# A change to a kernel

A Trainium2 kernel in raw Bass. Each change is traced through the code before it is run; then its result is given, and at the end why.

## The inputs

From the reference program:

~~~python
kernel_name = 'mk_early_fusion_d4_tok_img256_r4_555438'
~~~

The reference program's inputs, by name, type and shape:

~~~text
x: float32 [4, 1, 128, 512]
txt: float32 [4, 512, 64]
L0_tok_W: float32 [64, 64]
L0_tok_b: float32 [64]
L0_tok_pos_embed: float32 [1, 1024, 64]
L0_attn_Wq: float32 [64, 64]
L0_attn_bq: float32 [64]
L0_attn_Wk: float32 [64, 64]
L0_attn_bk: float32 [64]
L0_attn_Wv: float32 [64, 64]
L0_attn_bv: float32 [64]
L0_ffn_Wr: float32 [64, 8]
L0_ffn_br: float32 [8]
L0_ffn_W1: float32 [8, 64, 128]
L0_ffn_b1: float32 [8, 128]
L0_ffn_W2: float32 [8, 128, 64]
L0_ffn_b2: float32 [8, 64]
L0_ffn_gamma: float32 [64]
L0_ffn_beta: float32 [64]
L1_attn_w_qkv: float32 [192, 64]
L1_attn_b_qkv: float32 [192]
L1_attn_w_proj: float32 [64, 64]
L1_attn_b_proj: float32 [64]
L1_ffn_route_id: int32 [64]
L1_ffn_Wi: float32 [128, 64]
L1_ffn_bi: float32 [128]
L1_ffn_Wr: float32 [2, 16, 128, 128]
L1_ffn_br: float32 [2, 16, 128]
L1_ffn_Ws: float32 [2, 1, 128, 128]
L1_ffn_bs: float32 [2, 1, 128]
L1_ffn_Wo: float32 [64, 128]
L1_ffn_bo: float32 [64]
L2_attn_W: float32 [64, 64]
L2_attn_b: float32 [64]
L2_ffn_router_w: float32 [32, 64]
L2_ffn_router_b: float32 [32]
L2_ffn_W1: float32 [32, 64, 16]
L2_ffn_b1: float32 [32, 16]
L2_ffn_W2: float32 [32, 16, 64]
L2_ffn_b2: float32 [32, 64]
L3_attn_ln_gamma: float32 [64]
L3_attn_ln_beta: float32 [64]
L3_attn_Wq: float32 [64, 64]
L3_attn_bq: float32 [64]
L3_attn_Wk: float32 [64, 64]
L3_attn_bk: float32 [64]
L3_attn_Wv: float32 [64, 64]
L3_attn_bv: float32 [64]
L3_attn_Wpos: float32 [64, 64]
L3_attn_u_bias: float32 [4, 16]
L3_attn_v_bias: float32 [4, 16]
L3_attn_Wout: float32 [64, 64]
L3_attn_bout: float32 [64]
L3_ffn_ln1_w: float32 [64]
L3_ffn_ln2_w: float32 [64]
L3_ffn_wq: float32 [64, 64]
L3_ffn_wk: float32 [32, 64]
L3_ffn_wv: float32 [32, 64]
L3_ffn_wo: float32 [64, 64]
L3_ffn_router_w: float32 [8, 64]
L3_ffn_w1: float32 [8, 170, 64]
L3_ffn_w2: float32 [8, 64, 170]
L3_ffn_w3: float32 [8, 170, 64]
~~~

## The kernel

This version passes the check below. Parts that the changes do not touch are left out, as marked.

~~~python
import concourse.bass as bass
from concourse import mybir
from contextlib import ExitStack
import numpy as np
# ... lines 5 to 10 stand in the diff
B, D, P = 4, 64, 128
NP_, NT = 1024, 512
S = NP_ + NT
T = S // P
TP = NP_ // P
NB = S // 512
# ... lines 17 to 22 left out
HEADS, DH = 4, 16
E3, HC3 = 8, 85
TOPK = 64
# ... lines 26 to 28 left out
NEG = -4e30
# ... lines 30 to 32 left out
SIGNALS = {
# ... lines 34 to 58 left out
    "attn3a": {"queries_alone": 24, "probs_ready": 24, "pt_by_act": 48, "scores_ready": 24, "side_ready": 24,
        "pt_psum": 72, "ctx_ready": 24, "vec_step": 48, "side_read": 24, "max_ready": 24, "pt_by_vec": 24,
        "ctx_copied": 24},
    "rel3b": {"pool_step": 6, "rot_used": 6, "qv_ready": 6, "content_ready": 6, "q_psum": 6, "k_psum": 6,
        "rot_psum": 6, "k_copied": 6, "rot_ready": 6},
# ... lines 64 to 80 stand in the diff
        ("wr0", 65, E0), ("w1_0", 65, E0 * F0), ("w2_0", P, E0 * D), ("b2_0", P, E0 * D), ("gamma0", P, D), ("beta0", P, D),
        ("q1", 65, D), ("k1", 65, D), ("v1", 65, D), ("proj1", 65, D),
        ("wi1", 65, HID1), ("ws1", P, 2 * HID1), ("bs1", P, 2), ("wo1", P, D), ("bo1", P, D),
        ("w2a", 65, D), ("rw2", 65, E2), ("w1_2", P, C2 * P), ("w2_2", P, C2 * D), ("b2_2", P, D),
# ... lines 85 to 93 stand in the diff
for _name, _rows, _cols in const_layout():
    CONST_AT[_name] = (_rows, _at, _cols)
# ... lines 96 to 101 stand in the diff
        names = ["phase_left", "res_free"] + sorted({n for p in SIGNALS.values() for n in p})
# ... lines 103 to 109 left out
        return sum(SIGNALS[p].get(name, 0) for p in phases[:phases.index(phase)])
    def ended(self, phase):
        return (self.phases(phase).index(phase) + 1) * ENGINES
    def end_pass(self, eng, passes):
        eng.drain().then_inc(self.pass_ended, 1)
# ... lines 115 to 124 left out
class Phase:
    def __init__(self, ledger, name):
        self.led, self.name, self.mine = ledger, name, {}
    def mark(self, name):
        self.mine[name] = self.mine.get(name, 0) + 1
        seen = self.led.seen.setdefault(self.name, {})
        seen[name] = seen.get(name, 0) + 1
        return self.led.sems[name], 1
    def after(self, name, k):
        return self.led.sems[name], self.led.before(self.name, name) + k
    def own(self, name):
        return self.after(name, self.mine[name])
    def leave(self, eng):
        eng.drain().then_inc(self.led.sems["phase_left"], 1)
        eng.wait_ge(self.led.sems["phase_left"], self.led.ended(self.name))
PLAN = [
    ["embed", "attn0", "mean0"],
    ["route0"],
    ["moe0", "qkv1", "attn1", "moe1", "sim2", "attn2", "moe2", "rel3a", "attn3a", "rel3b", "attn3b",
# ... lines 144 to 159 stand in the diff
        sq = sb("sq", [P, T, D])
        ctxt = sb("ctxt", [P, T, D])
        res = sb("res", [P, T, D])
        v = sb("v", [P, T, D])
        hall = sb("hall", [P, B, T * D])
        xt = sb("xt", [P, S])
# ... lines 166 to 176 stand in the diff
        rowsum = sb("rowsum", [P, 48])
        qz = sb("qz", [P, HEADS, 2, P])
        rinv = sb("rinv", [P, 48])
# ... lines 180 to 195 left out
        ps = ctx.enter_context(nc.psum_tensor("ps", [P, 8, 512], F32))
        xp = qup[0:65, 0, 0:NP_]
        txt_in = qup[:, 1, 0:(T - TP) * D].rearrange("p (t d) -> p t d", d=D)
        prob = big[:, 0:2 * S].rearrange("p (s n) -> p s n", s=2)
# ... lines 200 to 207 left out
        qt = qlo[:, 0, :]
        kt = qlo[:, 1, :]
# ... lines 210 to 217 stand in the diff
        xx = big[:, 4608:4608 + T * P].rearrange("p (t r d) -> p t r d", r=2, d=D)
        def K(name):
            rows, at, cols = CONST_AT[name]
            return cst[0:rows, at:at + cols]
# ... lines 222 to 228 stand in the diff
        cand_left = spare[:, n_cand:2 * n_cand]
# ... lines 230 to 234 left out
        led = Ledger(nc, ctx)
        def dsem(name):
            return ctx.enter_context(nc.semaphore(name))
        consts_in = dsem("consts_in")
        patches_in = dsem("patches_in")
# ... lines 240 to 246 stand in the diff
                eng.wait_ge(*ph.own("vec_step"))
            return link
        def pool_chain(ph, pool):
            def link(ins):
                ins.then_inc(*ph.mark("pool_step"))
                pool.wait_ge(*ph.own("pool_step"))
# ... lines 253 to 257 left out
        def norm_vec(ph, dve, src, dst, n, centre=True, eps=LN_EPS):
# ... lines 259 to 288 left out
                nc.gpsimd.tensor_tensor(st[:, 4, t], st[:, 3, t], K("half")[:, t], ALU.pow).then_inc(*ph.mark("rstd_ready"))
# ... lines 290 to 293 left out
        def ready_vec(ph, dve, name="normed"):
            nc.vector.tensor_copy(st[:, 15, 0:1], st[:, 4, 0:1]).then_inc(*ph.mark(name))
        def transpose_pe(ph, src, banks, width=D):
# ... lines 297 to 300 left out
        def transpose_act(ph, act, dst, banks, n0=0, width=D):
# ... lines 302 to 304 left out
        def rows_pe(ph, w, src, banks, name, n=D):
# ... lines 306 to 357 left out
        def stack_act(ph, act):
            transpose_act(ph, act, xt, [0, 1, 2])
            for i, (hd, j, w) in enumerate(stack_blocks()):
                act.wait_ge(*ph.after("stack_psum", i + 1))
                nc.scalar.activation((q_stack, k_stack)[w][:, hd, 512 * j:512 * (j + 1)].bitcast(F32R), ps[:, 3 + i % 5, :],
                                     ACT.Identity, scale=(float(32 ** -0.5), 1.0)[w]).then_inc(*ph.mark("high_ready"))
        def stack_vec(ph, dve):
            for i, (hd, j, w) in enumerate(stack_blocks()):
                dve.wait_ge(*ph.after("high_ready", i + 1))
                for a, b in (((64, 128),), ((32, 64), (96, 128)))[w]:
                    part = (q_stack, k_stack)[w][a:b, hd, 512 * j:512 * (j + 1)]
                    ins = nc.vector.scalar_tensor_tensor(part.bitcast(F32R), ps[a:b, 3 + i % 5, :],
                                                         (float(32 ** -0.5), 1.0)[w], part, ALU.mult, ALU.subtract)
                ins.then_inc(*ph.mark("low_ready"))
            for i in range(2):
# ... lines 373 to 379 stand in the diff
            return sum(groups(kind, q) for _, q in units_of(kind)[:u])
        def slot_of(kind, u):
            return 0 if kind == "attn2" else u % 2
# ... lines 383 to 399 stand in the diff
            link = pool_chain(ph, pool)
            for u, (hd, q) in enumerate(units_of(kind)):
                slot, rows = head_rows(kind, hd)
                if u >= 2:
                    pool.wait_ge(*ph.after("side_ready" if kind.startswith("attn3") else "scores_ready", u - 1))
                src = qlo[rows, hd % 2, :] if kind.startswith("attn3") else qt[rows, :]
                nc.gpsimd.tensor_copy(qz[rows, slot, u % 2, :], src[:, q * P:(q + 1) * P]).then_inc(*ph.mark("queries_alone"))
                pool.wait_ge(*ph.own("queries_alone"))
        def attn_pe(ph, pe, kind):
            units = units_of(kind)
            def scores(u, j):
# ... lines 411 to 415 left out
                bank = ps[:, 3 * (u % 2) + j, :]
# ... lines 417 to 513 left out
            eng.wait_ge(*ph.after("pt_psum", before_groups(kind, u) + g + 1))
# ... lines 515 to 517 left out
        def attn_act(ph, act, kind):
            units = units_of(kind)
            def exps(u):
                q = units[u][1]
                n = tiles(kind, q) * P
                if kind == "attn2":
                    act.wait_ge(*ph.after("sparse_ready", u + 1))
                    src, bias = sparse, 0.0
                else:
                    act.wait_ge(*ph.after("max_ready", u + 1))
                    src = ps[:, 3 * (u % 2):3 * (u % 2) + NB, :].rearrange("p b n -> p (b n)")[:, 0:n]
                    bias = negmax[:, u:u + 1]
                if kind == "attn2" and u >= 1:
# ... lines 531 to 538 stand in the diff
                if u >= 2:
                    act.wait_ge(*ph.after("sparse_ready", u - 1))
                nc.scalar.copy(row_copy[u % 2], ps[:, 3 * (u % 2):3 * (u % 2) + NB, :].rearrange("p b n -> p (b n)"))\
                    .then_inc(*ph.mark("row_copied"))
            if kind == "attn2":
                copy_row(0)
                copy_row(1)
            else:
                exps(0)
            for u in range(len(units)):
                if kind == "attn2":
                    if u + 2 < len(units):
                        copy_row(u + 2)
                    exps(u)
                for g in range(groups(kind, units[u][1])):
                    if copier(kind, g) == "pt_by_act":
                        copy_group(ph, act, kind, u, g, nc.scalar.copy)
                    if g == 0 and u + 1 < len(units) and kind != "attn2" and not kind.startswith("attn3"):
                        exps(u + 1)
                if u + 1 < len(units) and kind.startswith("attn3"):
                    exps(u + 1)
        def attn_vec(ph, dve, kind, dest):
# ... lines 561 to 576 left out
            def place_side(u):
                hd, q = units[u]
                flat = ps[:, 3 * (u % 2):3 * (u % 2) + NB, :].rearrange("p b n -> p (b n)")
                dve.wait_ge(*ph.after("scores_ready", u + 1))
# ... lines 581 to 586 left out
                dve.wait_ge(*ph.own("side_read"))
            def maxima(u):
                hd, q = units[u]
                n = tiles(kind, q) * P
# ... lines 591 to 599 stand in the diff
                    def beside(step):
                        if ahead and step == 4:
# ... lines 602 to 605 left out
                    src = cand[u % 2]
                    for r in range(TOPK // 8):
                        nc.vector.max(top8[:, r, :], src).then_inc(*ph.mark("vec_step"))
                        k = ph.mine["vec_step"]
                        beside(2 * r)
                        dve.wait_ge(*ph.after("vec_step", k))
                        nc.vector.match_replace(cand_left, top8[:, r, :], src, -4.0).then_inc(*ph.mark("vec_step"))
# ... lines 613 to 615 left out
                        src = cand_left
# ... lines 617 to 627 left out
                    with dve.If(any_row > 0):
                        src = row
                        for r in range(TOPK // 8):
                            nc.vector.max(top8[:, r, :], src)
                            dve.drain()
                            nc.vector.match_replace(sparse, top8[:, r, :], src, -4.0)
                            dve.drain()
                            src = sparse
                        nc.vector.scalar_tensor_tensor(sparse, sparse, -3.0, row, ALU.is_lt, ALU.mult)
# ... lines 637 to 649 stand in the diff
                    candidates(0, i)
                dve.wait_ge(*ph.own("cand_step"))
# ... lines 652 to 656 left out
            for u in range(len(units)):
# ... lines 658 to 670 left out
                dve.wait_ge(*ph.after("probs_ready", u + 1))
# ... lines 672 to 677 stand in the diff
            def put(u, hd, q, o, r):
                return nc.vector.tensor_scalar(ctxt[:, q, w * hd:w * hd + w], o, r, None, ALU.mult)
            return put
# ... lines 681 to 693 left out
        def _(sp):
# ... lines 695 to 701 stand in the diff
            sp.dma_start(kup[0:D, 0, :], pe_up).then_inc(consts_in, 16)
            sp.dma_start(kup[0:D, 1, :], pe_up).then_inc(consts_in, 16)
            def load_tokens(b):
                sp.dma_start(xp, patches[bass.ds(b, 1), :, :].rearrange("a p n -> (a p) n")).then_inc(patches_in, 16)
                sp.dma_start(txt_in, txt[bass.ds(b, 1), :, :].rearrange("a (t p) d -> (a p) t d", p=P)).then_inc(patches_in, 16)
# ... lines 707 to 740 left out
        def _(pool):
# ... lines 742 to 754 left out
            with pool.Fori(0, B) as b:
# ... lines 756 to 771 left out
                nc.gpsimd.tensor_tensor(st[:, 4, :], st[:, 3, :], K("half")[:, T:2 * T], ALU.pow).then_inc(*ph.mark("rstd_ready"))
# ... lines 773 to 777 left out
                for half, name in enumerate(("rel3a", "rel3b")):
# ... lines 779 to 786 left out
                    for i in range(2 * NB):
# ... lines 788 to 794 left out
                        pool.wait_ge(*ph.own("rot_used"))
                    ph.leave(pool)
                    ph = Phase(led, "attn3" + "ab"[half])
                    attn_pool(ph, pool, "attn3" + "ab"[half])
                    ph.leave(pool)
# ... lines 800 to 817 stand in the diff
                led.end_pass(pool, b + (B + 2))
        @block.scalar
        def _(act):
# ... lines 821 to 837 left out
            with act.Fori(0, B) as b:
# ... lines 839 to 886 left out
                for half, name in enumerate(("rel3a", "rel3b")):
# ... lines 888 to 891 left out
                    for i in range(2 * NB):
                        s, j = i // NB, i % NB
                        hd = 2 * half + s
                        bank, cols = 4 * (i % 2), slice(512 * j, 512 * (j + 1))
# ... lines 896 to 898 left out
                        nc.scalar.activation(qv[0:DH, i % 2, :], ps[0:DH, bank, :], ACT.Identity,
                                             bias=bias3[0:DH, hd:hd + 1], scale=0.125).then_inc(*ph.mark("qv_ready"))
                        if half == 0 and i == 0:
                            act.wait_ge(*ph.after("upper_cleared", 1))
                        for content in (qlo, qup):
                            ins = nc.scalar.activation(content[64:80, s, cols], ps[64:80, bank, :], ACT.Identity,
                                                       bias=bias3[64:80, hd:hd + 1], scale=0.125)
# ... lines 906 to 908 left out
                    attn_act(ph, act, "attn3" + "ab"[half])
                    ph.leave(act)
# ... lines 911 to 921 stand in the diff
                transpose_act(ph, act, xt, [0, 1, 2], n0=NB)
                for j in range(NB):
                    nc.scalar.copy(x_high[:, 512 * j:512 * (j + 1)].bitcast(F32R), ps[:, j, :]).then_inc(*ph.mark("high_ready"))
                act.wait_ge(*ph.after("exp_in", 1))
                nc.scalar.activation(lg[:, 1, :], lg[:, 0, :], ACT.Exp).then_inc(*ph.mark("exp_out"))
# ... lines 927 to 931 left out
                ph.leave(act)
# ... lines 933 to 941 stand in the diff
                ins.then_inc(*ph.mark("emb_psum"))
# ... lines 943 to 948 left out
                pe.wait_ge(*ph.after("normed", 1))
# ... lines 950 to 958 left out
            with pe.Fori(0, B) as b:
# ... lines 960 to 1091 left out
                pe.wait_ge(*ph.after("xt_copied", NB))
                rows_pe(ph, W("wout3"), xt, [3, 4], "proj_psum")
                pe.wait_ge(*ph.after("normed", 1))
# ... lines 1095 to 1114 stand in the diff
                pe.wait_ge(*ph.after("xt_copied", NB))
                rows_pe(ph, W("wo4"), xt, [3, 4], "proj_psum")
                pe.wait_ge(*ph.after("normed", 1))
                transpose_pe(ph, xx.rearrange("p t r d -> p t (r d)"), [0, 1, 2], width=P)
                pe.wait_ge(*ph.after("xt_copied", 2 * NB))
# ... lines 1120 to 1134 left out
                for n in range(NB * E3):
                    j, e = n // E3, n % E3
                    for c in range(2):
# ... lines 1138 to 1142 left out
                        for k, name in enumerate(("gate_psum", "up_psum")):
                            at = (k * E3 * 2 + 2 * e + c) * HC3
# ... lines 1145 to 1155 left out
        def _(dve):
# ... lines 1157 to 1163 stand in the diff
            nc.vector.tensor_copy(experts[0:D, :].bitcast(F32R), experts_in[0:D, :])
            for rows in (xt[D:P, :], mean_t[D:P, :], w1s[D:P, :, :], klo[D:P, :, :], kup[D:P, :, :], qz[:, :, :, :]):
                nc.vector.memset(rows, 0.0)
            nc.vector.drain()
# ... lines 1168 to 1229 left out
            with dve.Fori(0, B) as b:
# ... lines 1231 to 1287 left out
                nc.vector.tensor_reduce(st[:, 3, :], sq[:, :, :], AX.X, ALU.add).then_inc(*ph.mark("var_ready"))
# ... lines 1289 to 1353 left out
                for i in range(2):
                    dve.wait_ge(*ph.after("proj_psum", i + 1))
                    link(nc.vector.tensor_tensor(h[:, 6 * i:6 * i + 6, :], rows_bank([3, 4], i), h[:, 6 * i:6 * i + 6, :], ALU.add))
                norm_vec(ph, dve, h[:, :, :], y[:, :, :], 1)
# ... lines 1358 to 1375 stand in the diff
                for i in range(2):
                    dve.wait_ge(*ph.after("proj_psum", i + 1))
                    ins = nc.vector.tensor_tensor(y[:, 6 * i:6 * i + 6, :], rows_bank([3, 4], i), y[:, 6 * i:6 * i + 6, :], ALU.add)
                ins.then_inc(*ph.mark("proj_read"))
                dve.wait_ge(*ph.own("proj_read"))
                norm_vec(ph, dve, y[:, :, :], x[:, :, :], 1, centre=False, eps=RMS_EPS)
                for half in range(2):
                    link(nc.vector.tensor_tensor(xx[:, :, half, :], x[:, :, :], per_token(K("rms2")), ALU.mult))
                ready_vec(ph, dve)
                link(nc.vector.tensor_tensor(y[:, :, :], y[:, :, :], h[:, :, :], ALU.add))
                for j in range(NB):
                    cols = slice(512 * j, 512 * (j + 1))
# ... lines 1388 to 1438 left out
                        mix(n // E3 - 1)
# ... lines 1440 to 1445 stand in the diff
    i = np.arange(P)
    c["ident"] = np.eye(P)
# ... lines 1448 to 1468 left out
    for hd in range(HEADS):
# ... lines 1470 to 1507 left out
    for hd in range(HEADS):
# ... lines 1509 to 1522 left out
    turned = np.concatenate([np.arange(DH // 2, DH), np.arange(DH // 2)])
# ... lines 1524 to 1535 left out
    for name, (rows, at, cols) in CONST_AT.items():
        assert c[name].shape == (rows, cols), (name, c[name].shape)
        part = c[name]
# ... lines 1539 to 1557 left out
~~~

## The check

Each version is built for the chip and then run in the instruction-level simulator with its race detector on. The run must end, and the outputs must be finite and agree with the reference within bounds. A version can fail by a data race, a semaphore race, a deadlock, NaN or inf, wrong values, a read of memory that it has not written, or a refusal by the build. The simulator fills memory that was never written with NaN and refuses most reads of bytes that still belong to an earlier tile.

## Change 1, to the kernel above

~~~diff
--- before.py
+++ after.py
@@ -5,6 +5,7 @@
 F32 = mybir.dt.float32
 I32 = mybir.dt.int32
 F32R = mybir.dt.float32r
+BF16 = mybir.dt.bfloat16
 ALU = mybir.AluOpType
 ACT = mybir.ActivationFunctionType
 AX = mybir.AxisListType
@@ -64,17 +65,19 @@
     "attn3b": {"queries_alone": 24, "probs_ready": 24, "pt_by_act": 48, "scores_ready": 24, "side_ready": 24,
         "pt_psum": 72, "ctx_ready": 24, "vec_step": 48, "side_read": 24, "max_ready": 24, "pt_by_vec": 24,
         "ctx_copied": 24},
-    "rope4": {"rstd_ready": 4, "rope_used": 6, "xt_copied": 6, "xt_psum": 6, "proj_psum": 2, "v_psum": 1,
-        "rope_psum": 6, "vec_step": 21, "var_ready": 4, "normed": 1, "rope_ready": 6},
-    "attn4": {"queries_alone": 48, "probs_ready": 48, "pt_by_act": 48, "scores_ready": 48, "pt_psum": 96,
-        "ctx_ready": 48, "vec_step": 144, "max_ready": 48, "ctx_copied": 48, "pt_by_vec": 48},
+    "rope4": {"rstd_ready": 4, "xt_copied": 6, "xt_psum": 6, "proj_psum": 2, "qkv_psum": 3, "turned_ready": 3,
+        "high_ready": 3, "low_ready": 3, "spread_ready": 3, "stack_psum": 18, "stack_by_act": 9, "stack_by_vec": 9, "rows_cleared": 4,
+        "vec_step": 24, "var_ready": 4, "normed": 1},
+    "attn4": {"part_ready": 64, "part_read": 64, "shift_ready": 3, "shift_psum": 3, "shift_by_act": 6, "shift_by_vec": 6,
+        "cross_psum": 96, "cross_done": 96, "sums_ready": 3, "sums_copied": 3, "turn_psum": 3, "ctx_written": 3,
+        "vec_step": 7},
     "moe4": {"rstd_ready": 2, "xt_copied": 6, "high_ready": 3, "exp_out": 1, "silu_ready": 48, "xt_psum": 6,
         "proj_psum": 2, "logit_psum": 1, "gate_psum": 48, "up_psum": 48, "down_psum": 24, "proj_read": 1,
         "vec_step": 54, "var_ready": 2, "normed": 1, "low_ready": 3, "exp_in": 1, "gated": 48, "mixed": 12},
 }
 def const_layout():
     return [
-        ("ident", P, P), ("mask_low", P, P), ("mask_line", P, P + 1), ("mask_future", P, P), ("neg", P, 1),
+        ("ident", P, P), ("mask_low", P, P), ("mask_line", P, P + 1),
         ("mean", P, P), ("half", P, 2 * T), ("iota8", P, 8), ("iota32", P, 32),
         ("tok_w", 65, D), ("pos", P, TP * D),
         ("q0", 65, D), ("k0", 65, D), ("v0", 65, D),
@@ -85,9 +88,10 @@
         ("gamma3", P, D), ("beta3", P, D), ("wq3", 64, HEADS * 80), ("bq3", 80, HEADS), ("uv3", 80, HEADS),
         ("v3", 65, D), ("wk3", 65, HEADS * DH), ("wpos3", DH, HEADS * 2 * D), ("wout3", 65, D),
         ("rot_c", 64, S), ("rot_s", 64, S),
-        ("rms1", P, D), ("rms2", P, D), ("wq4", 64, 2 * P), ("wk4", 64, 2 * P), ("wv4", 64, 32), ("wo4", 64, D),
-        ("rope_c", P, S), ("rope_s", P, S),
+        ("rms1", P, D), ("rms2", P, D), ("wo4", 64, D),
         ("rt4", 64, E3), ("w2_4", HC3, E3 * 2 * D), ("w1_4", P, E3 * 2 * HC3), ("w3_4", P, E3 * 2 * HC3),
+        ("rope_c", P, S), ("rope_s", P, S), ("wq4", 64, 2 * P), ("wk4", 64, 2 * P), ("wv4", 64, 32),
+        ("mask_future", P, P), ("neg", P, 1),
     ]
 CONST_AT = {}
 _at = 0
@@ -96,6 +100,7 @@
     _at += _cols
 CONST_COLS = _at
 EXPERT_AT = CONST_AT["w1_4"][1]
+SETUP_AT = CONST_AT["rope_c"][1]
 class Ledger:
     def __init__(self, nc, ctx):
         self.nc, self.seen = nc, {}
@@ -144,16 +149,16 @@
      "rope4", "attn4", "moe4"],
 ]
 def units_of(kind):
-    heads = {"attn0": [0], "attn1": [0, 1], "attn2": [0], "attn3a": [0, 1], "attn3b": [2, 3], "attn4": [0, 1, 2, 3]}[kind]
+    heads = {"attn0": [0], "attn1": [0, 1], "attn2": [0], "attn3a": [0, 1], "attn3b": [2, 3]}[kind]
     return [(h, q) for h in heads for q in range(T)]
 def build(nc, consts, patches, txt, route, w_route, pe_low, pe_up, out):
     with ExitStack() as ctx:
         def sb(name, shape, dt=F32):
             return ctx.enter_context(nc.sbuf_tensor(name, shape, dt))
         cst = sb("cst", [P, EXPERT_AT])
-        with nc.sbuf_tensor("experts_in", [P, CONST_COLS - EXPERT_AT], F32) as experts_in:
+        with nc.sbuf_tensor("experts_in", [P, SETUP_AT - EXPERT_AT], F32) as experts_in:
             pass
-        experts = sb("experts", [P, CONST_COLS - EXPERT_AT])
+        experts = sb("experts", [P, SETUP_AT - EXPERT_AT])
         h = sb("h", [P, T, D])
         x = sb("x", [P, T, D])
         y = sb("y", [P, T, D])
@@ -166,11 +171,18 @@
         with nc.sbuf_tensor("qlo", [P, 2, S], F32) as qlo, nc.sbuf_tensor("qup", [P, 2, S], F32) as qup:
             pass
         q_stack = sb("q_stack", [P, 2, S])
+        q_more = sb("q_more", [P, 2, S])
         k_stack = sb("k_stack", [P, 2, S])
         x_high, x_low = q_stack[:, 0, :], q_stack[:, 1, :]
         klo = sb("klo", [P, 2, S])
         kup = sb("kup", [P, 2, S])
         big = sb("big", [P, 4 * S])
+        setup_in = big
+        rope_t = sb("rope_t", [P, 2, T, DH])
+        w_qkv4 = sb("w_qkv4", [P, P])
+        row_max = sb("row_max", [P, 2, 16])
+        ident_b = sb("ident_b", [P, P], BF16)
+        future_b = sb("future_b", [P, P], BF16)
         rw = sb("rw", [P, 2, NG, HID1 + 1])
         st = sb("st", [P, 16, T])
         negmax = sb("negmax", [P, 48])
@@ -210,8 +222,12 @@
         qv = big[:, 0:2 * 512].rearrange("p (s n) -> p s n", s=2)
         rt1 = big[0:D, 1024:2048].rearrange("p (s n) -> p s n", s=2)
         rt2 = big[0:D, 2048:3072].rearrange("p (s n) -> p s n", s=2)
-        rp1 = big[:, 0:S]
-        rp2 = big[:, S:2 * S]
+        turned = big[:, 0:T * 96].rearrange("p (t e d) -> p t e d", e=6, d=DH)
+        crossed = big[:, T * 96:(T + 4) * 96].rearrange("p (t e d) -> p t e d", e=6, d=DH)
+        halves = big[:, (T + 4) * 96:(5 * T + 4) * 96].rearrange("p (t e w d) -> p t e w d", e=6, w=4, d=DH)
+        weight = big[:, 0:8 * 512].rearrange("p (s n) -> p s n", s=8)
+        sums = big[:, 8 * 512:9 * 512]
+        shift = sq[:, 0:8, :].rearrange("p (t u) d -> p t (u d)", u=2)
         sg = big[0:HC3, 0:1024].rearrange("p (s n) -> p s n", s=2)
         hh = big[0:HC3, 1024:1024 + 2048].rearrange("p (s c n) -> p s c n", s=2, c=2)
         moe_w = big[:, 4096:4096 + 512]
@@ -222,7 +238,9 @@
         def W(name):
             _, at, cols = CONST_AT[name]
             return cst[:, at:at + cols]
+        STACK_BANKS = (0, 1, 2, 3, 7)
         ident = K("ident")
+        v4 = v[:, :, :].rearrange("p t (g d) -> p t g d", g=2)
         wsi = K("ws1").rearrange("p (l n) -> p l n", l=2)
         spare = ctxt[:, :, :].rearrange("p t d -> p (t d)")
         n_cand = CHUNKS * PER_CHUNK
@@ -240,7 +258,9 @@
         route_in = dsem("route_in")
         weights_in = dsem("weights_in")
         stored = dsem("stored")
-        CONST_DMAS = 16 * 7
+        tables_psum = dsem("tables_psum")
+        tables_copied = dsem("tables_copied")
+        CONST_DMAS = 16 * 8
         def chain(ph, eng):
             def link(ins):
                 ins.then_inc(*ph.mark("vec_step"))
@@ -373,7 +393,7 @@
                 dve.wait_ge(*ph.after("v_psum", i + 1))
                 nc.vector.tensor_copy(v[:, 6 * i:6 * i + 6, :], rows_bank([1, 2], i))
         def tiles(kind, q):
-            return q + 1 if kind == "attn4" else T
+            return T
         def groups(kind, q):
             return -(-tiles(kind, q) // 4)
         def before_groups(kind, u):
@@ -383,17 +403,17 @@
         def early(kind):
             return kind in ("attn0", "attn1")
         def copier(kind, g):
-            return "pt_by_vec" if kind != "attn2" and (g == 1 or (g == 2 and kind == "attn4")) else "pt_by_act"
+            return "pt_by_vec" if kind != "attn2" and g == 1 else "pt_by_act"
         def copied(kind, u, g):
             name = copier(kind, g)
             last = sum(copier(kind, i) == name for i in range(g + 1))
             return name, last + sum(copier(kind, i) == name for _, q in units_of(kind)[:u] for i in range(groups(kind, q)))
         def context_of(kind, hd):
-            w, at = {"attn0": (D, 0), "attn1": (32, 32 * hd), "attn2": (D, 0), "attn4": (DH, DH * (hd // 2))}.get(
+            w, at = {"attn0": (D, 0), "attn1": (32, 32 * hd), "attn2": (D, 0)}.get(
                 kind, (DH, DH * hd))
             return ps[:, 7, 448 + at:448 + at + w]
         def alone(kind):
-            return kind == "attn4" or kind.startswith("attn3")
+            return kind.startswith("attn3")
         def head_rows(kind, hd):
             return (2, slice(64, 80)) if kind.startswith("attn3") else (hd, slice(32 * hd, 32 * hd + 32))
         def attn_pool(ph, pool, kind):
@@ -531,8 +551,7 @@
                     act.wait_ge(*ph.after("pt_psum", before_groups(kind, u)))
                 elif u >= 2:
                     act.wait_ge(*ph.after("pt_psum", before_groups(kind, u - 1)))
-                scale = 0.25 if kind == "attn4" else 1.0
-                nc.scalar.activation(prob[:, slot_of(kind, u), 0:n], src, ACT.Exp, bias=bias, scale=scale,
+                nc.scalar.activation(prob[:, slot_of(kind, u), 0:n], src, ACT.Exp, bias=bias,
                                      accum_out=rowsum[:, u:u + 1]).then_inc(*ph.mark("probs_ready"))
             def copy_row(u):
                 act.wait_ge(*ph.after("scores_ready", u + 1))
@@ -591,9 +610,6 @@
                 flat = ps[:, 3 * (u % 2):3 * (u % 2) + NB, :].rearrange("p b n -> p (b n)")
                 if kind != "attn2":
                     dve.wait_ge(*ph.after("scores_ready", u + 1))
-                if kind == "attn4":
-                    link(nc.vector.copy_predicated(flat[:, q * P:(q + 1) * P], K("mask_future").bitcast(I32),
-                                                   K("neg").to_broadcast([P, P])))
                 if kind == "attn2":
                     row, cand_c = row_copy[u % 2], cand[u % 2].rearrange("p (c k) -> p c k", c=CHUNKS)
                     ahead = u + 1 < len(units)
@@ -637,13 +653,8 @@
                         dve.drain()
                     nc.vector.tensor_copy(limit, last).then_inc(*ph.mark("sparse_ready"))
                     return
-                if kind == "attn4":
-                    link(nc.vector.tensor_reduce(st[:, 14, u % T:u % T + 1], flat[:, 0:n], AX.X, ALU.max, negate=True))
-                    nc.vector.tensor_scalar(negmax[:, u:u + 1], st[:, 14, u % T:u % T + 1], 0.25, None, ALU.mult)\
-                        .then_inc(*ph.mark("max_ready"))
-                else:
-                    nc.vector.tensor_reduce(negmax[:, u:u + 1], flat[:, 0:n], AX.X, ALU.max, negate=True)\
-                        .then_inc(*ph.mark("max_ready"))
+                nc.vector.tensor_reduce(negmax[:, u:u + 1], flat[:, 0:n], AX.X, ALU.max, negate=True)\
+                    .then_inc(*ph.mark("max_ready"))
             if kind == "attn2":
                 dve.wait_ge(*ph.after("row_copied", 1))
                 for i in range(CAND_OPS):
@@ -672,6 +683,156 @@
                 link(nc.vector.reciprocal(rinv[:, u:u + 1], rowsum[:, u:u + 1]))
                 dve.wait_ge(*ph.after("ctx_ready", u + 1))
                 dest(u, hd, q, context_of(kind, hd), rinv[:, u:u + 1]).then_inc(*ph.mark("ctx_copied"))
+        def q4(e):
+            return (q_stack, q_more)[e // 2][:, e % 2, :]
+        def k4(g):
+            return k_stack[:, g, :]
+        def parts4(jb):
+            return [(hd, 4 * jb + i, lo, min(lo + 8, 4 * jb + i + 1))
+                    for i in range(4) for hd in range(HEADS) for lo in range(0, 4 * jb + i + 1, 8)]
+        def parts_before(jb):
+            return sum(len(parts4(i)) for i in range(jb))
+        def steps4(jb):
+            return 4 * (jb + 1)
+        def cross_before(jb):
+            return sum(HEADS * steps4(i) for i in range(jb))
+        def reach(jb, kt):
+            return max(0, kt - 4 * jb) * P
+        def causal_pe(ph, pe):
+            def part(jb, i):
+                hd, q, lo, hi = parts4(jb)[i]
+                n = parts_before(jb) + i
+                if n >= 2:
+                    pe.wait_ge(*ph.after("part_read", n - 1))
+                for j in range(lo, hi, 4):
+                    end = min(j + 4, hi)
+                    bank = ps[:, 2 * (n % 2) + (j - lo) // 4, 0:(end - j) * P]
+                    last = end == q + 1
+                    ins = nc.tensor.matmul(bank, q4(hd)[0:66, q * P:(q + 1) * P].bitcast(F32R),
+                                           k4(hd // 2)[0:66, j * P:end * P].bitcast(F32R), start=True, stop=not last,
+                                           skip_group_check=True)
+                    if last:
+                        ins = nc.tensor.matmul(bank[:, (q - j) * P:(q - j + 1) * P], ident_b[:, :], future_b[:, :],
+                                               start=False, stop=True, skip_group_check=True)
+                ins.then_inc(*ph.mark("part_ready"))
+            def shifts(jb):
+                pe.wait_ge(*ph.after("shift_ready", jb + 1))
+                if jb >= 2:
+                    pe.wait_ge(*ph.after("ctx_written", jb - 1))
+                for i in range(4):
+                    ins = nc.tensor.matmul(ps[:, 4, i * P:(i + 1) * P], shift[:, i, :], ident, start=True, stop=True)
+                ins.then_inc(*ph.mark("shift_psum"))
+            def cross(jb, kt, hd):
+                n = cross_before(jb) + HEADS * kt + hd
+                off = reach(jb, kt)
+                if kt == 0 and hd == 0:
+                    pe.wait_ge(*ph.after("shift_by_act", 2 * (jb + 1)))
+                    pe.wait_ge(*ph.after("shift_by_vec", 2 * (jb + 1)))
+                if n >= 2:
+                    pe.wait_ge(*ph.after("cross_done", n - 1))
+                bank = ps[:, 5 + n % 2, :]
+                edge = kt >= 4 * jb
+                ins = nc.tensor.matmul(bank[:, off:512], k4(hd // 2)[0:66, kt * P:(kt + 1) * P].bitcast(F32R),
+                                       q4(hd)[0:66, 512 * jb + off:512 * (jb + 1)].bitcast(F32R), start=True, stop=not edge,
+                                       skip_group_check=True)
+                if edge:
+                    ins = nc.tensor.matmul(bank[:, off:off + P], future_b[:, :], ident_b[:, :], start=False, stop=True,
+                                           skip_group_check=True)
+                ins.then_inc(*ph.mark("cross_psum"))
+            def weigh(jb, kt):
+                n = cross_before(jb) + HEADS * kt
+                off = reach(jb, kt)
+                if kt == 0 and jb >= 1:
+                    pe.wait_ge(*ph.after("sums_copied", jb))
+                pe.wait_ge(*ph.after("cross_done", n + HEADS))
+                for hd in range(HEADS):
+                    ins = nc.tensor.matmul(ps[32 * hd:32 * hd + 32, 7, off:512], v4[:, kt, hd // 2, :],
+                                           weight[:, (n + hd) % 8, off:512], start=(kt == 0), stop=(kt == steps4(jb) - 1))
+                if kt == steps4(jb) - 1:
+                    ins.then_inc(*ph.mark("sums_ready"))
+            def turn_back(jb):
+                pe.wait_ge(*ph.after("sums_copied", jb + 1))
+                if jb >= 1:
+                    pe.wait_ge(*ph.after("ctx_written", jb))
+                if jb + 1 < NB:
+                    pe.wait_ge(*ph.after("shift_by_act", 2 * (jb + 2)))
+                    pe.wait_ge(*ph.after("shift_by_vec", 2 * (jb + 2)))
+                for i in range(4):
+                    ins = nc.tensor.transpose(ps[:, 4, i * P:(i + 1) * P], sums[:, i * P:(i + 1) * P], ident)
+                ins.then_inc(*ph.mark("turn_psum"))
+            for i in range(len(parts4(0))):
+                part(0, i)
+            shifts(0)
+            for jb in range(NB):
+                ahead = len(parts4(jb + 1)) if jb + 1 < NB else 0
+                for kt in range(steps4(jb)):
+                    for hd in range(HEADS):
+                        cross(jb, kt, hd)
+                    if kt == 0 and jb > 0:
+                        turn_back(jb - 1)
+                    for i in range(ahead * kt // steps4(jb), ahead * (kt + 1) // steps4(jb)):
+                        part(jb + 1, i)
+                    if kt > 0:
+                        weigh(jb, kt - 1)
+                weigh(jb, steps4(jb) - 1)
+                if jb + 1 < NB:
+                    shifts(jb + 1)
+            turn_back(NB - 1)
+        def causal_act(ph, act):
+            def shift_rows(jb):
+                act.wait_ge(*ph.after("shift_psum", jb + 1))
+                for hd in (0, 1):
+                    nc.scalar.copy(q4(hd)[64:66, 512 * jb:512 * (jb + 1)].bitcast(F32R), ps[32 * hd:32 * hd + 2, 4, :])\
+                        .then_inc(*ph.mark("shift_by_act"))
+            shift_rows(0)
+            for jb in range(NB):
+                for kt in range(steps4(jb)):
+                    off = reach(jb, kt)
+                    for hd in range(HEADS):
+                        n = cross_before(jb) + HEADS * kt + hd
+                        act.wait_ge(*ph.after("cross_psum", n + 1))
+                        nc.scalar.activation(weight[:, n % 8, off:512], ps[:, 5 + n % 2, off:512], ACT.Exp)\
+                            .then_inc(*ph.mark("cross_done"))
+                if jb + 1 < NB:
+                    shift_rows(jb + 1)
+                act.wait_ge(*ph.after("sums_ready", jb + 1))
+                if jb >= 1:
+                    act.wait_ge(*ph.after("turn_psum", jb))
+                nc.scalar.copy(sums, ps[:, 7, :]).then_inc(*ph.mark("sums_copied"))
+        def causal_vec(ph, dve):
+            link = chain(ph, dve)
+            def give(jb):
+                dve.wait_ge(*ph.after("turn_psum", jb + 1))
+                out4 = ps[:, 4, :].rearrange("p (t e d) -> p t e d", t=4, e=HEADS)
+                scale = rinv[:, 0:16].rearrange("p (t e) -> p t e", e=HEADS)
+                link(nc.vector.reciprocal(scale, out4[:, :, :, DH]))
+                nc.vector.tensor_tensor(ctxt[:, 4 * jb:4 * jb + 4, :].rearrange("p t (e d) -> p t e d", e=HEADS),
+                                        out4[:, :, :, 0:DH], scale.unsqueeze(3).to_broadcast([P, 4, HEADS, DH]), ALU.mult)\
+                    .then_inc(*ph.mark("ctx_written"))
+            for jb in range(NB):
+                for i, (hd, q, lo, hi) in enumerate(parts4(jb)):
+                    n = parts_before(jb) + i
+                    dve.wait_ge(*ph.after("part_ready", n + 1))
+                    unit = 4 * (q % 4) + hd
+                    src = ps[:, 2 * (n % 2):2 * (n % 2) + 2, :].rearrange("p b n -> p (b n)")[:, 0:(hi - lo) * P]
+                    ins = nc.vector.tensor_reduce(row_max[:, lo // 8, unit:unit + 1], src, AX.X, ALU.max)
+                    ins.then_inc(*ph.mark("part_read"))
+                dve.wait_ge(*ph.own("part_read"))
+                if 4 * jb + 1 > 8 - 1:
+                    link(nc.vector.tensor_tensor(row_max[:, 0, :], row_max[:, 0, :], row_max[:, 1, :], ALU.max))
+                if jb >= 1:
+                    dve.wait_ge(*ph.after("shift_psum", jb))
+                pair = shift[:, :, :].rearrange("p t (e c) -> p (t e) c", e=HEADS)
+                link(nc.vector.tensor_scalar(pair[:, :, 0].bitcast(F32R), row_max[:, 0, :], -1.0, None, ALU.mult))
+                nc.vector.scalar_tensor_tensor(pair[:, :, 1].bitcast(F32R), row_max[:, 0, :], -1.0, pair[:, :, 0],
+                                               ALU.mult, ALU.subtract).then_inc(*ph.mark("shift_ready"))
+                dve.wait_ge(*ph.after("shift_psum", jb + 1))
+                for hd in (2, 3):
+                    nc.vector.tensor_copy(q4(hd)[64:66, 512 * jb:512 * (jb + 1)].bitcast(F32R), ps[32 * hd:32 * hd + 2, 4, :])\
+                        .then_inc(*ph.mark("shift_by_vec"))
+                if jb >= 1:
+                    give(jb - 1)
+            give(NB - 1)
         def add_to_h(u, hd, q, o, r):
             return nc.vector.scalar_tensor_tensor(h[:, q, :], o, r, h[:, q, :], ALU.mult, ALU.add)
         def to_ctxt(w):
@@ -695,7 +856,8 @@
             half = EXPERT_AT // 2
             sp.dma_start(cst[:, 0:half], consts[:, 0:half]).then_inc(consts_in, 16)
             sp.dma_start(cst[:, half:EXPERT_AT], consts[:, half:EXPERT_AT]).then_inc(consts_in, 16)
-            sp.dma_start(experts_in[:, :], consts[:, EXPERT_AT:CONST_COLS]).then_inc(consts_in, 16)
+            sp.dma_start(experts_in[:, :], consts[:, EXPERT_AT:SETUP_AT]).then_inc(consts_in, 16)
+            sp.dma_start(setup_in[:, 0:CONST_COLS - SETUP_AT], consts[:, SETUP_AT:CONST_COLS]).then_inc(consts_in, 16)
             sp.dma_start(route_sb[:, :], route).then_inc(route_in, 16)
             for s in range(2):
                 sp.dma_start(klo[0:D, s, :], pe_low).then_inc(consts_in, 16)
@@ -800,18 +962,20 @@
                 ph = Phase(led, "rope4")
                 norm_pool(ph, pool, 1)
                 norm_pool(ph, pool, 2)
-                for i in range(2 * NB):
-                    j = i // 2
-                    dst = (qt, kt)[i % 2]
-                    cols = slice(512 * j, 512 * (j + 1))
-                    pool.wait_ge(*ph.after("rope_ready", i + 1))
-                    nc.gpsimd.tensor_tensor(dst[:, cols], rp1[:, (i % 2) * 512:(i % 2) * 512 + 512],
-                                            rp2[:, (i % 2) * 512:(i % 2) * 512 + 512], ALU.add).then_inc(*ph.mark("rope_used"))
-                    pool.wait_ge(*ph.own("rope_used"))
+                for rows, what in ((q_stack[64:66, :, :], 0.0), (q_more[64:66, :, :], 0.0), (k_stack[64:66, :, :], 1.0),
+                                   (v4[:, :, :, DH:DH + 1], 1.0)):
+                    nc.gpsimd.memset(rows, what).then_inc(*ph.mark("rows_cleared"))
+                    pool.wait_ge(*ph.own("rows_cleared"))
+                for j in range(NB):
+                    ts = slice(4 * j, 4 * j + 4)
+                    pool.wait_ge(*ph.after("low_ready", j + 1))
+                    nc.gpsimd.tensor_copy(halves[:, ts, 0:HEADS, 2:4, :].rearrange("p t e w d -> p t e (w d)"),
+                                          halves[:, ts, 0:HEADS, 0:2, :].rearrange("p t e w d -> p t e (w d)"))
+                    nc.gpsimd.tensor_copy(halves[:, ts, HEADS:6, 2, :], halves[:, ts, HEADS:6, 1, :])
+                    nc.gpsimd.tensor_copy(halves[:, ts, HEADS:6, 3, :], halves[:, ts, HEADS:6, 0, :])\
+                        .then_inc(*ph.mark("spread_ready"))
                 ph.leave(pool)
-                ph = Phase(led, "attn4")
-                attn_pool(ph, pool, "attn4")
-                ph.leave(pool)
+                Phase(led, "attn4").leave(pool)
                 ph = Phase(led, "moe4")
                 norm_pool(ph, pool, 1)
                 ph.leave(pool)
@@ -911,11 +1075,19 @@
                 ph = Phase(led, "rope4")
                 transpose_act(ph, act, xt, [0, 1, 2])
                 transpose_act(ph, act, xt, [0, 1, 2], n0=NB)
-                act.wait_ge(*ph.after("v_psum", 1))
-                nc.scalar.copy(v[:, :, 0:32], ps[:, 3, 0:T * 32].rearrange("p (t d) -> p t d", d=32))
+                for j in range(NB):
+                    act.wait_ge(*ph.after("turned_ready", j + 1))
+                    nc.scalar.copy(halves[:, 4 * j:4 * j + 4, :, 0, :].bitcast(F32R), turned[:, 4 * j:4 * j + 4, :, :])\
+                        .then_inc(*ph.mark("high_ready"))
+                for i in range(0, 6 * NB, 2):
+                    j, e = i // 6, i % 6
+                    act.wait_ge(*ph.after("stack_psum", i + 1))
+                    dst = q4(e) if e < HEADS else k4(e - HEADS)
+                    nc.scalar.activation(dst[0:64, 512 * j:512 * (j + 1)].bitcast(F32R), ps[0:64, STACK_BANKS[i % 5], :],
+                                         ACT.Identity, scale=0.25 if e < HEADS else 1.0).then_inc(*ph.mark("stack_by_act"))
                 ph.leave(act)
                 ph = Phase(led, "attn4")
-                attn_act(ph, act, "attn4")
+                causal_act(ph, act)
                 ph.leave(act)
                 ph = Phase(led, "moe4")
                 transpose_act(ph, act, xt, [0, 1, 2])
@@ -933,9 +1105,15 @@
                 led.end_pass(act, b + (B + 2))
         @block.tensor
         def _(pe):
+            pe.wait_ge(consts_in, CONST_DMAS)
+            for k in range(2):
+                for t in range(T):
+                    ins = nc.tensor.transpose(ps[:, 1 + k, t * DH:(t + 1) * DH], setup_in[0:DH, k * S + t * P:k * S + (t + 1) * P],
+                                              ident[0:DH, 0:DH])
+            ins.then_inc(tables_psum, 1)
+            pe.wait_ge(tables_copied, 1)
             with pe.Fori(0, B) as b:
                 ph = Phase(led, "embed")
-                pe.wait_ge(consts_in, CONST_DMAS)
                 pe.wait_ge(patches_in, 32 * (b + 1))
                 for t in range(TP):
                     ins = nc.tensor.matmul(ps[:, 0, t * D:(t + 1) * D], xp[:, t * P:(t + 1) * P], K("tok_w"), start=True, stop=True)
@@ -1095,20 +1273,24 @@
                 transpose_pe(ph, x, [0, 1, 2])
                 pe.wait_ge(*ph.after("xt_copied", 2 * NB))
                 for t in range(T):
-                    ins = nc.tensor.matmul(ps[:, 3, t * 32:(t + 1) * 32], xt[:, t * P:(t + 1) * P], W("wv4"), start=True, stop=True)
-                ins.then_inc(*ph.mark("v_psum"))
-                for i in range(2 * NB):
-                    j, w = i // 2, ("wq4", "wk4")[i % 2]
-                    bank = 4 + 2 * (i % 2)
-                    if i >= 2:
-                        pe.wait_ge(*ph.after("rope_ready", i - 1))
-                    for r in range(2):
-                        ins = nc.tensor.matmul(ps[:, bank + r, :], W(w)[:, r * P:(r + 1) * P], xt[:, 512 * j:512 * (j + 1)],
-                                               start=True, stop=True)
-                    ins.then_inc(*ph.mark("rope_psum"))
+                    ins = nc.tensor.matmul(ps[:, 4 + t // 4, (t % 4) * P:(t % 4 + 1) * P], xt[:, t * P:(t + 1) * P], w_qkv4[:, :],
+                                           start=True, stop=True)
+                    if t % 4 == 3:
+                        ins.then_inc(*ph.mark("qkv_psum"))
+                for i in range(6 * NB):
+                    j, e = i // 6, i % 6
+                    if e == 0:
+                        pe.wait_ge(*ph.after("spread_ready", j + 1))
+                    if i >= 5:
+                        k = i - 5
+                        pe.wait_ge(*ph.after(("stack_by_act", "stack_by_vec")[k % 2], k // 2 + 1))
+                    for t in range(4):
+                        ins = nc.tensor.transpose(ps[0:64, STACK_BANKS[i % 5], t * P:(t + 1) * P],
+                                                  halves[:, 4 * j + t, e, :, :].rearrange("p w d -> p (w d)"), ident)
+                    ins.then_inc(*ph.mark("stack_psum"))
                 ph.leave(pe)
                 ph = Phase(led, "attn4")
-                attn_pe(ph, pe, "attn4")
+                causal_pe(ph, pe)
                 ph.leave(pe)
                 ph = Phase(led, "moe4")
                 transpose_pe(ph, ctxt, [0, 1, 2])
@@ -1157,7 +1339,20 @@
             dve.wait_ge(consts_in, CONST_DMAS)
             for layer in range(2):
                 nc.vector.tensor_tensor(wsi[:, layer, :], wsi[:, layer, :], ident, ALU.add)
-            rough = big[:, 0:CONST_COLS - EXPERT_AT]
+            nc.vector.memset(w_qkv4[:, :], 0.0)
+            nc.vector.tensor_copy(ident_b[:, :], ident)
+            nc.vector.tensor_scalar(future_b[:, :], setup_in[:, 2 * S + 544:2 * S + 544 + P].bitcast(I32), NEG, None, ALU.mult)
+            nc.vector.drain()
+            at = 2 * S
+            for n, (heads, step, to) in enumerate(((HEADS, 1, 0), (2, 2, 64))):
+                w = setup_in[0:64, at + 256 * n:at + 256 * n + P].rearrange("p (e z) -> p e z", z=32 * step)
+                nc.vector.tensor_copy(w_qkv4[0:64, to:to + DH * heads].rearrange("p (e d) -> p e d", d=DH), w[:, :, 0:DH])
+            nc.vector.tensor_copy(w_qkv4[0:64, 96:P], setup_in[0:64, at + 512:at + 544])
+            dve.wait_ge(tables_psum, 1)
+            for k in range(2):
+                nc.vector.tensor_copy(rope_t[:, k, :, :], ps[:, 1 + k, 0:T * DH].rearrange("p (t d) -> p t d", d=DH))
+            dve.drain().then_inc(tables_copied, 1)
+            rough = big[:, 0:SETUP_AT - EXPERT_AT]
             nc.vector.tensor_copy(rough.bitcast(F32R), experts_in[:, :])
             nc.vector.drain()
             nc.vector.tensor_tensor(experts[D:P, :].bitcast(F32R), experts_in[D:P, :], rough[D:P, :], ALU.subtract)
@@ -1358,18 +1553,38 @@
                 norm_vec(ph, dve, y[:, :, :], x[:, :, :], 2, centre=False, eps=RMS_EPS)
                 link(nc.vector.tensor_tensor(x[:, :, :], x[:, :, :], per_token(K("rms1")), ALU.mult))
                 ready_vec(ph, dve)
-                for i in range(2 * NB):
-                    j = i // 2
-                    bank, o, cols = 4 + 2 * (i % 2), (i % 2) * 512, slice(512 * j, 512 * (j + 1))
-                    dve.wait_ge(*ph.after("rope_psum", i + 1))
-                    if i >= 2:
-                        dve.wait_ge(*ph.after("rope_used", i - 1))
-                    nc.vector.tensor_tensor(rp1[:, o:o + 512], ps[:, bank, :], K("rope_c")[:, cols], ALU.mult)
-                    nc.vector.tensor_tensor(rp2[:, o:o + 512], ps[:, bank + 1, :], K("rope_s")[:, cols], ALU.mult)\
-                        .then_inc(*ph.mark("rope_ready"))
+                dve.wait_ge(*ph.after("rows_cleared", 4))
+                for j in range(NB):
+                    ts = slice(4 * j, 4 * j + 4)
+                    dve.wait_ge(*ph.after("qkv_psum", j + 1))
+                    rows = ps[:, 4 + j, :].rearrange("p (t e d) -> p t e d", t=4, d=DH)
+                    both = [P, 4, 6, DH]
+                    if j >= 1:
+                        dve.wait_ge(*ph.after("turned_ready", j))
+                    nc.vector.tensor_tensor(turned[:, ts, :, :], rows[:, :, 0:6, :],
+                                            rope_t[:, 0, ts, :].unsqueeze(2).to_broadcast(both), ALU.mult)
+                    half = DH // 2
+                    for a in (0, half):
+                        o = half - a
+                        nc.vector.tensor_tensor(crossed[:, :, :, a:a + half], rows[:, :, 0:6, o:o + half],
+                                                rope_t[:, 1, ts, a:a + half].unsqueeze(2).to_broadcast([P, 4, 6, half]), ALU.mult)
+                    link(nc.vector.tensor_copy(v4[:, ts, :, 0:DH], rows[:, :, 6:8, :]))
+                    nc.vector.tensor_tensor(turned[:, ts, :, :], turned[:, ts, :, :], crossed[:, :, :, :], ALU.add)\
+                        .then_inc(*ph.mark("turned_ready"))
+                for j in range(NB):
+                    ts = slice(4 * j, 4 * j + 4)
+                    dve.wait_ge(*ph.after("high_ready", j + 1))
+                    nc.vector.tensor_tensor(halves[:, ts, :, 1, :].bitcast(F32R), turned[:, ts, :, :], halves[:, ts, :, 0, :],
+                                            ALU.subtract).then_inc(*ph.mark("low_ready"))
+                for i in range(1, 6 * NB, 2):
+                    j, e = i // 6, i % 6
+                    dve.wait_ge(*ph.after("stack_psum", i + 1))
+                    dst = q4(e) if e < HEADS else k4(e - HEADS)
+                    nc.vector.tensor_scalar(dst[0:64, 512 * j:512 * (j + 1)].bitcast(F32R), ps[0:64, STACK_BANKS[i % 5], :],
+                                            0.25 if e < HEADS else 1.0, None, ALU.mult).then_inc(*ph.mark("stack_by_vec"))
                 ph.leave(dve)
                 ph = Phase(led, "attn4")
-                attn_vec(ph, dve, "attn4", to_ctxt(DH))
+                causal_vec(ph, dve)
                 ph.leave(dve)
                 ph = Phase(led, "moe4")
                 link = chain(ph, dve)
@@ -1440,6 +1655,9 @@
                 mix(NB - 1)
                 ph.leave(dve)
                 led.end_pass(dve, b + (B + 2))
+        assert all(led.seen.get(p, {}) == SIGNALS[p] for p in SIGNALS), [
+            (p, n, SIGNALS[p].get(n), led.seen.get(p, {}).get(n)) for p in SIGNALS
+            for n in {*SIGNALS[p], *led.seen.get(p, {})} if SIGNALS[p].get(n) != led.seen.get(p, {}).get(n)]
         return led
 def _tables():
     c = {}
~~~

### Trace

1. The hunks in order.
- BF16 alias; SIGNALS for rope4 and attn4 rewritten.
- const_layout: rope_c, rope_s, wq4, wk4, wv4, mask_future and neg move behind SETUP_AT, out of `cst`.
- Allocation: q_more, rope_t, w_qkv4, row_max, ident_b, future_b; setup_in aliases big.
- Views turned, crossed, halves, weight and sums in big; shift in sq; v4 in v; STACK_BANKS 0,1,2,3,7.
- Semaphores tables_psum and tables_copied; CONST_DMAS 16*8.
- attn4 branches leave the shared attention helpers; causal_pe, causal_act and causal_vec arrive (banks 0-3 parts, 4 shift and turn, 5-6 cross, 7 sums).
- SP gets one more DMA; Pool, ACT, PE and DVE get a new rope4; PE and DVE get a preamble; a count assert is added.

2. Space. Removed from cst: 1536+1536+256+256+32+128+1 = 3745 columns, 14980 B. Added: 12288 (q_more) + 1536 + 512 + 128 + 256 + 256 = 14976 B. Growth is -4 B. setup_in needs 3745 of big's 6144 columns. halves ends at (5*12+4)*96 = 6144, exactly 4S. weight ends at 4096 and sums at 4608.

3. Preamble. DMAs: two cst, experts_in, setup, two klo, two kup = 8, so 128 is right. PE waits `consts_in`, transposes [16,128] blocks into banks 1 and 2 (192 columns), and increments tables_psum. DVE waits for it, copies rope_t, and `dve.drain().then_inc(tables_copied, 1)` precedes the write of `rough` over big. PE's reads of big are finished by then, and DVE's own reads are drained. Neither wait is circular. The memset of w_qkv4 is drained before the partial copies. Offsets: wq4 at 2S, wk4 at 2S+256, wv4 at 2S+512, mask at 2S+544. All match the layout.

4. Does `future_b` overflow? It reads mask_future as I32 and multiplies by -4e30. An integer 1 gives -4e30, fine in bf16. The bits of float 1.0 would overflow to -inf, and 0 * -inf in the identity matmul is NaN. The packing lines after `part = c[name]` are left out. The I32 view is consistent with integer masks, but this stays open.

5. rope4, DVE at j=0: turned, two crossed writes, then `link(...)` on the v4 copy. That wait covers the earlier VectorE instructions on the strict FIFO before the add reads them. At j=1 `turned_ready` 1 guards crossed. Patterns keep at most three free dimensions (t,e,d). ACT writes the high part, DVE the low; Pool copies hi,lo into slots 2,3 for q and lo,hi for k, so the 64-row product holds all four terms. The last Pool copy carries spread_ready; each Q7 core runs its share in order, so completion covers all three.

6. rope4, PE: qkv goes to banks 4,5,6; bank 4's projection was read before `normed`. Stack i=0..17 uses five banks. At i=5, k=0 waits stack_by_act 1; i=6 waits stack_by_vec 1; i=17, k=12 waits stack_by_act 7. Nine each match. vec_step rises 21 to 24 by three links. Pool's memsets of q_stack, q_more and k_stack touch rows 64:66, disjoint from the 0:64 writes, and DVE waits rows_cleared 4 before writing v4.

7. Parts. jb=0: 16; jb=1: 16 (up to 8 tiles); jb=2: 32. Total 64. Part n waits part_read n-1, so its bank pair is free. The combine runs only for jb=2 (9 > 7), the only block with two parts. Parts for jb+1 read q rows 64:66 while still zero: `shifts(jb+1)` needs shift_ready, which follows part_read. The -max pair is written only afterwards.

8. Bank 4. shifts(0); shifts(1) comes after cross(0) waited 2 and 2; turn_back(0) waits shift_by 4 and sums_copied 1; shifts(2) waits ctx_written 1; turn_back(1) waits shift_by 6 and ctx_written 1; turn_back(2) waits ctx_written 2. Every reader is closed.

9. Is there a cycle? In jb=1, DVE sits in give(0) waiting turn_psum 1. PE issues turn_back(0) at kt=0 before any part(2), and it needs sums_copied 1; ACT copies after shift_rows(1) and sums_ready 1, both produced before cross(1). cross(1,0,2), n=18, waits cross_done 17, available once ACT enters jb=1. At the end give(1) needs turn_back(1), behind cross(2,0), behind shift_by_vec 6, which DVE has already given. No cycle.

10. Weight slots. exp n overwrites slot n%8, last read by weigh of n-8. cross n was issued after that weigh, and the Trainium skill's TensorE page has matmuls complete in program order, so cross_psum n+1 closes it. Banks 5 and 6: cross n waits cross_done n-1, the exp of n-2. Bank 7: weigh at kt=0 waits sums_copied jb. ACT's overwrite of sums waits turn_psum jb.

11. weigh writes four quadrants of bank 7, each with start at kt=0. The skill's PSUM page makes the zero region bank x quadrant, so the heads do not clear each other. Later kt write off:512, where the bits are already set. The stop covers only 384:512, and skip_group_check is absent here though cross has it. If the group check is by address this might object; the page gives last_mm no effect in hardware. Unresolved, no printed line fails.

12. Mask orientation: parts add future_b[q,k]; cross adds future_b.T. Correct. v4 columns 17..31 hold old finite values and produce unused rows. The unused shift columns are old sq data, written by the norms. rinv reuse in give(2) follows turn_psum 3, which follows ctx_written 2.

13. Operand legality: k_stack[64:66] is memset as F32 and read as F32R; 0.0 and 1.0 are exact. The Trainium skill does not say whether an unrounded producer is refused. ACT and DVE move two rows from partitions 0,32,64,96 to 64, aligned quadrants. DVE takes at most one PSUM input.

14. Counts for the assert: cross 16+32+48 = 96; vec_step 3+1+3 = 7; shift_by_act and shift_by_vec 6 each. All match SIGNALS.

15. No printed line fails. What remains is the hidden mask packing, the group check in weigh and the F32 memset under an F32R read. The riskiest new access is the reuse of weight slots, closed by `act.wait_ge(*ph.after("cross_psum", n + 1))`. The forecast is a pass.

Verdict before the run: it passes the check (chance of passing: 70 in 100).

### Result

The version passed the check. It also gave the right result on a Trainium2 chip.

## Why change 1 passed

A near version failed with a data race:

~~~text
PsumBankConflict: PSUM bank conflict (core 0): PE WRITE(ps) and the earlier DVE READ(ps) both use PSUM bank 4, partitions 0-31, and nothing orders them: the earlier instruction is DVE instruction #2044 and engine PE is only synchronized with DVE instructions through #2042.
Prior Instruction I-12729 : DVE TensorTensor wait:S[vec_step]>=545 out=[dt.float32@ctxt_set+256:[[768, 128], [1, 256]]] in=[dt.float32@ps_set+2048:[[4096, 128], [32, 16], [1, 16]], dt.float32@rinv_set:[[48, 128], [1, 16], [0, 16]]] op=AluOpType.mult  update:S[ctx_written]++1
[cut]
~~~

From that version to this one:

~~~diff
--- before.py
+++ after.py
@@ -753,4 +753,6 @@
             def turn_back(jb):
                 pe.wait_ge(*ph.after("sums_copied", jb + 1))
+                if jb >= 1:
+                    pe.wait_ge(*ph.after("ctx_written", jb))
                 if jb + 1 < NB:
                     pe.wait_ge(*ph.after("shift_by_act", 2 * (jb + 2)))
~~~

The easiest place to break was PSUM bank 4, which carries both the shift rows and the turned-back sums. `give(jb)` reads the bank twice: in the reciprocal and in the multiply that marks `ctx_written`. `shifts(2)` already waits for `ctx_written` 1 and is issued before `turn_back(1)`, so give(0) is covered twice. For `turn_back(2)` nothing else covers give(1): `shifts` has no fourth call, the `if jb + 1 < NB` waits are skipped, and `sums_copied` 3 comes from ScalarE, whose wait for `turn_psum` 2 shows only that give(1) may start. The line that closes it is `pe.wait_ge(*ph.after("ctx_written", jb))`.

The near version lacks that line and its `if`. Its message names a VectorE multiply reading bank 4 and writing `ctxt_set+256`. Since 4 * 1 * 64 = 256, this is give(1). The PE write is not named; it is likely the transposes of `turn_back(2)`. PE is synchronized only through #2042, before #2044. The order comes from the code and the conflict from the message; the Trainium skill's PSUM page also has two engines on one bank and quadrant at once raise a hardware error.

The trace in hindsight. The forecast was right. Step 8 decided it: "turn_back(2) waits ctx_written 2" is exactly the wait that the near version lacks. Recounted and confirmed: -4 B growth, 64 parts, 96 crosses, 7 `vec_step`, and 6 each for `shift_by_act` and `shift_by_vec`. Step 15 called the weight slots the riskiest access; the near run points to bank 4 instead, a matter of ranking. Step 4 rested on left-out packing lines, and steps 11 and 13 left the group check in `weigh` and the F32 memset under an F32R read open. The pass settles these for this version: the integer mask gives finite values, `weigh` is accepted without `skip_group_check`, and the F32 memset under an F32R read is accepted.

To carry over. When one PSUM bank is reused in turn for two purposes in a software-pipelined loop, check each writer against the last reader in the first, middle and last trips. The last trip can lose the waits that an interleaved stage or an `if jb + 1 < NB` supplied before.
